# A change to a kernel

A Trainium2 kernel in raw Bass. Each change is traced through the code before it is run; then its result is given, and at the end why.

## The kernel

This version passes the check below. Parts that the changes do not touch are left out, as marked.

~~~python
import math
from collections import deque
from contextlib import ExitStack
import concourse.bass as bass
from concourse import mybir
class Item:
    def __init__(self, at, per, c, total):
        self.at, self.per, self.c, self.total = at, per, c, total
        self.index = c if at is None else at * per + c
    def of(self, ring, passes=0):
        slot = self.c % ring
        n = self.c // ring + passes * len(range(slot, self.total, ring))
# ... lines 13 to 17 left out
def run_steps(eng, per_turn, stages):
    def events(turn):
        found = []
        for order, (lag, stage, items, total, lo, hi) in enumerate(stages):
            for j in range(items):
                i = turn * items + j - lag
                if lo <= i < hi:
                    found.append((j / items, order, i, i < 4 or i == total - 1))
# ... lines 26 to 37 left out
    while t < end:
        stretch = 1
        while t + stretch < end and not kinds[t - first][1] and kinds[t + stretch - first] == kinds[t - first]:
            stretch += 1
        if stretch >= 3 and t > 0:
            with eng.Fori(t, t + stretch) as at:
# ... lines 44 to 48 left out
class Plan:
    def __init__(self, n_nodes, n_edges, part, slabs):
        block = part * slabs
        blocks = -(-n_nodes // block)
        z, spread = 4.5, 1500
# ... lines 54 to 62 left out
        while b < blocks:
            e = b + 1
            while e < blocks and before((e + 1) * block) - before(b * block) <= spread:
                e += 1
            supers.append((b, e))
# ... lines 68 to 70 left out
        for i, (b, e) in enumerate(supers):
# ... lines 72 to 76 left out
            self.tiles_of.append(t_n)
            self.slot_of.append(slot)
# ... lines 79 to 91 left out
        self.order, self.at, left, tiles, done = [], [], list(range(len(supers))), 0, 0
        total = sum(self.tiles_of)
        while left:
# ... lines 95 to 97 left out
            self.order.append(i)
# ... lines 99 to 103 left out
        for i in self.order:
            for t in range(0, self.tiles_of[i], 4):
                n = min(4, self.tiles_of[i] - t)
                q = len(self.quads)
                self.quads.append((i, self.slot_of[i] + t, t, n))
                for u in range(n):
                    lo, hi = self.bands[self.slot_of[i] + t + u]
                    for b in range(lo // block, -(-hi // block)):
                        p0, p1 = (max(lo, b * block) - b * block) // slabs, (min(hi, (b + 1) * block) - b * block) // slabs
                        use.append((place[b], q, u, b, p0, p1 - p0))
        self.last_pair, self.first_use, self.last_use = [0] * len(self.quads), [blocks] * len(self.quads), [0] * len(self.quads)
        for m, (pos, q, u, b, p0, pw) in enumerate(sorted(use)):
            self.pairs.append((q, u, b, p0, pw))
            self.pairs_at[pos].append(m)
# ... lines 118 to 121 left out
class Count:
    def __init__(self):
        self.n = 0
    def up(self, by=1):
        self.n += by
        return self.n
def gnn_kernel(nc, x, src, dst, edge_attr, w0, b0, g0, be0, w1, b1, g1, be1, mw1, mb1, mw2, mb2, out):
# ... lines 129 to 136 left out
    P, S = 128, 8
    BLOCK = P * S
    BLOCKS = -(-N // BLOCK)
# ... lines 140 to 159 left out
    X_RING, Y_RING, HOTS, QUADS, ATTRS, ROWS_P = 10, 10, 6, 12, 5, 3
# ... lines 161 to 209 left out
    with ctx:
        held.append(ctx)
# ... lines 212 to 230 left out
        with fast:
            held.append(fast)
# ... lines 233 to 243 left out
            stat_a, stat_b = sbs("stat_a", 2, [P, COLS4, 3]), sbs("stat_b", 2, [P, COLS4, 3])
            scale_a, shift_a, var_a, rstd_a, var_c = (
                sbs(n, 2, [P, COLS4]) for n in ("scale_a", "shift_a", "var_a", "rstd_a", "var_c"))
# ... lines 247 to 254 left out
            with early:
                held.append(early)
# ... lines 257 to 278 left out
            x0_f = x_f + y_f
            hid_f = [t[0:D + 1, 0:BLOCK] for t in rows_f[0:2]]
            stored, in_ready = sems("stored", 3), sems("in_ready", 4)
            x0_in, x_in_f = sems("x0_in", X_RING + Y_RING), sems("x_in_f", X_RING)
# ... lines 283 to 287 left out
            scales_done, spread_done, x_shifted, gained_f = (
                sem(n) for n in ("scales_done", "spread_done", "x_shifted", "gained_f"))
# ... lines 290 to 295 left out
        with general:
            held.append(general)
# ... lines 298 to 325 left out
            before = sb("before", [P, U, GROUP], bf16)
# ... lines 327 to 396 left out
        def all_done(eng, ring_sems, total, passes, value):
            for j, s in enumerate(ring_sems):
                eng.wait_ge(s, value * passes * len(range(j, total, len(ring_sems))))
# ... lines 400 to 415 left out
        def table_written(eng, stage):
            for j in range(3):
                eng.wait_ge(stored[j], stored_before(stage + 1, j))
# ... lines 419 to 432 left out
        def high_free(eng, turn):
            if turn >= HIGHS:
                b_layer, b_q = divmod(turn - HIGHS, QUAD_N)
                eng.wait_ge(pair_done, b_layer * PAIRS + plan.last_pair[b_q] + 1)
# ... lines 437 to 457 left out
        def fast_sync(sp):
            ring0 = len(x0_f)
            for i in range(BLOCKS + ring0):
# ... lines 461 to 466 left out
                if i < BLOCKS:
                    parts = parts_at(i)
                    sp.dma_start(x0_f[i % ring0][0:parts, :, :].rearrange("p s d -> p (s d)"),
                                 rows(x, plan.at[i], parts)).then_inc(x0_in[i % ring0], 16)
# ... lines 471 to 480 left out
                    k = i % X_RING
                    if i >= X_RING:
                        if layer == 0:
                            sp.wait_ge(kept[k], 16 * (i // X_RING))
                        else:
                            sp.wait_ge(summed_f, i - X_RING + 1)
                    parts = parts_at(i)
                    sp.dma_start(x_f[k][0:parts, :, :].rearrange("p s d -> p (s d)"),
                                 rows((x, skip)[layer], plan.at[i], parts)).then_inc(x_in_f[k], 16)
                def keep_x(i):
                    k = i % X_RING
                    parts = parts_at(i)
                    sp.wait_ge(x_shifted, i + 1)
                    sp.dma_start(rows(skip, plan.at[i], parts),
                                 x_f[k][0:parts, :, :].rearrange("p s d -> p (s d)")).then_inc(kept[k], 16)
                if layer == 1:
                    for k in range(X_RING):
                        sp.wait_ge(kept[k], 16 * len(range(k, BLOCKS, X_RING)))
                for i in range(-3, BLOCKS + lag):
                    if i + 3 < BLOCKS:
                        load_in(i + 3)
                    j = i + (2, 1)[layer]
                    if 0 <= j < BLOCKS:
                        load_x(j)
                    if layer == 0 and 0 <= i - 3 < BLOCKS:
                        keep_x(i - 3)
                    k = i - lag
                    if k >= 0:
                        if layer == 0:
                            sp.wait_ge(applied, BLOCKS + k + 1)
                        sp.wait_ge(cols_done, (layer + 1) * BATCHES + k // 4 + 1)
                        sp.dma_start(rows(to, plan.at[k]), row_slabs(k, to_w).rearrange("p s d -> p (s d)")
                                     ).then_inc(stored[k // 4 % 3], 16)
            table_written(sp, 2)
            r = None
            for i in range(-3, BLOCKS + 4):
                if i + 3 < BLOCKS:
                    k = i + 3
                    if k >= 4:
                        sp.wait_ge(skip_done, k - 3)
                    else:
                        sp.wait_ge(self_done, 2 * BLOCKS)
                    sp.dma_start(in_f[k % 4][:, 0:S * (D + 2)], rows(table2, plan.at[k])).then_inc(in_ready[k % 4], 16)
                for q in plan.quads_at[i + 2] if 0 <= i + 2 < BLOCKS else ():
                    sup, _, t, n = plan.quads[q]
                    if q >= ATTRS:
                        sp.wait_ge(messages, q - ATTRS + 1)
                    if t == 0:
                        r = sp.value_load(starts[0:1, sup:sup + 1], min_val=0, max_val=E - P * plan.tiles_of[sup])
                    sp.dma_start(attr_f[q % ATTRS][:, 0:n * D].rearrange("p (u d) -> p u d", u=n),
                                 edge_attr[ds(r + t * P, n * P), :].rearrange("(u p) d -> p u d", p=P)
                                 ).then_inc(attr_in[q % ATTRS], 16)
                if i - 4 >= 0:
                    k = i - 4
                    sp.wait_ge(out_done, k + 1)
                    parts = parts_at(k)
                    sp.dma_start(rows(out, plan.at[k], parts),
                                 y_f[k % Y_RING][0:parts, :, :].rearrange("p s d -> p (s d)")
                                 ).then_inc(out_stored[k % Y_RING], 16)
            for j in range(Y_RING):
                sp.wait_ge(out_stored[j], 16 * len(range(j, BLOCKS, Y_RING)))
        def prologue_pool(pool):
            pool.memset(ones[:, :], 1.0).then_inc(pool_set, 1)
            for i, t_n in enumerate(plan.tiles_of):
                last = pool.memset(bound[:, i:i + 1], float(E - P * t_n))
            last.then_inc(pool_set, 1)
            pool.memset(ident_f[:, :], 0.0).then_inc(pool_set, 1)
            pool.wait_ge(pool_set, SET_FILL)
            pool.affine_select(out=ident_f[:, :], in_=ident_f[:, :], compare_op=ALU.not_equal, fill=1.0,
                               base=0, pattern=[[-1, P]], channel_multiplier=1).then_inc(pool_set, 1)
            pool.memset(zeros_b[:, :], 0.0)
            pool.iota(count_p[:, :], [[1, P]], base=0, channel_multiplier=0, allow_small_or_imprecise_dtypes=True)
            pool.iota(count_c[:, :], [[1, COLS]], base=0, channel_multiplier=0, allow_small_or_imprecise_dtypes=True)
            pool.iota(node_at[:, :, :], [[1, S], [S, P]], base=0, channel_multiplier=0,
                      allow_small_or_imprecise_dtypes=True).then_inc(pool_set, 1)
            pool.memset(band_lo[:, :], 0.0)
            pool.memset(band_hi[:, :], 0.0).then_inc(pool_set, 1)
            pool.wait_ge(pool_set, SET_EMPTY)
            for slot, (lo, hi) in plan.bands.items():
                pool.memset(band_lo[:, slot:slot + 1], float(lo))
# ... lines 561 to 568 stand in the diff
                table = (table0, table1, table2)[layer]
                for q, (_, slot, _, n) in enumerate(plan.quads):
                    g, turn = quad_slot(layer, q)
                    if turn >= QUADS:
                        b_layer, b_q = divmod(turn - QUADS, QUAD_N)
                        pool.wait_ge(pair_done, b_layer * PAIRS + plan.last_pair[b_q] + 1)
                    for u in range(n):
                        pool.indirect_dma_start(
# ... lines 577 to 590 stand in the diff
            dve.memset(src_rows[:, :, :], 0).then_inc(dve_part, 1)
            dve.wait_ge(lin_in, 16)
            dve.wait_ge(pool_set, SET_ONES)
            dve.tensor_copy(dst_linf[:, :], dst_lin[:, :]).then_inc(v_step, 1)
            dve.wait_ge(v_step, step.up())
            for i, (b, _) in enumerate(plan.supers):
                if i >= 2:
                    dve.wait_ge(v_step, step.n - 1)
                dve.scalar_tensor_tensor(out=below[i % 2][:, :], in0=dst_linf[:, :], scalar=float(b * BLOCK),
                                         in1=ones[0:LIN_P, :], op0=ALU.is_lt, op1=ALU.mult,
                                         accum_out=counts[:, i:i + 1]).then_inc(v_step, 1)
                step.up()
            dve.wait_ge(v_step, step.n)
            dve.sem_inc(dve_part, 1)
            dve.wait_ge(pe_part, RANKED)
            dve.wait_ge(pool_set, SET_BOUND)
            dve.tensor_tensor(starts[:, :], ps[2][0:1, 0, 0:SUPERS], bound[:, :], ALU.min).then_inc(dve_part, 1)
            dve.wait_ge(fast_weights, 16 * 12)
            dve.tensor_scalar(w1a_f[0:D, :], w1s_f[:, :], g0c_f[:, :], None, ALU.mult)
            dve.tensor_scalar(turn_w1[:, 0:1], g0c_f[:, :], -1.0, None, ALU.mult).then_inc(dve_part, 1)
            dve.wait_ge(dst_in, 16 * SUPERS)
            dve.tensor_copy(dst_rowsf[:, :, :], dst_rows[:, :, :]).then_inc(dve_part, 1)
            dve.wait_ge(pe_part, TURNED_W1)
            dve.tensor_copy(w1a_f[D:D + 2, :], ps[3][0:2, 0, 0:D])
            dve.wait_ge(pe_part, TURNED_DST)
            dve.tensor_copy(dst_whole[:, :], ps[1][:, 0, 0:SLOTS])
            dve.tensor_copy(dst_of[:, :], ps[1][:, 0, 0:SLOTS]).then_inc(v_step, 1)
            dve.wait_ge(v_step, step.up())
            dve.tensor_scalar(part_w[:, :], dst_whole[:, :], 3, P - 1, ALU.arith_shift_right, ALU.bitwise_and)
            dve.tensor_scalar(high_w[:, :], dst_whole[:, :], 10, 3, ALU.arith_shift_right, ALU.logical_shift_left)
            dve.tensor_scalar(low_w[:, :], dst_whole[:, :], S - 1, None, ALU.bitwise_and).then_inc(v_step, 1)
            dve.wait_ge(v_step, step.up())
            dve.tensor_copy(part_fl[:, :], part_w[:, :])
            dve.tensor_tensor(col_fl[:, :], high_w[:, :], low_w[:, :], ALU.add).then_inc(v_step, 1)
            dve.wait_ge(v_step, step.up())
            dve.wait_ge(pool_set, SET_COUNTS)
            for m, (i, slot, n) in enumerate(CHUNKS):
                b, e = plan.supers[i]
                c = (e - b) * S
                if m >= 2:
                    dve.wait_ge(chunk_used, m - 1)
                dve.tensor_tensor(hot_p[m % 2][:, 0:n * P].rearrange("e (t p) -> e t p", p=P),
                                  count_p[:, :].unsqueeze(1).to_broadcast([P, n, P]),
                                  part_fl[:, slot:slot + n].unsqueeze(2).to_broadcast([P, n, P]), ALU.is_equal)
                dve.tensor_tensor(hot_c[m % 2][:, 0:n * c].rearrange("e (t c) -> e t c", c=c),
                                  count_c[:, b * S:e * S].unsqueeze(1).to_broadcast([P, n, c]),
                                  col_fl[:, slot:slot + n].unsqueeze(2).to_broadcast([P, n, c]), ALU.is_equal
                                  ).then_inc(chunk_ready, 1)
            dve.wait_ge(src_in, 16 * SUPERS)
            dve.tensor_copy(src_rowsf[:, :, :], src_rows[:, :, :]).then_inc(dve_part, 1)
            dve.wait_ge(pool_set, SET_BANDS)
            dve.tensor_tensor(above[:, :], dst_of[:, :], band_lo[:, :], ALU.is_ge)
            dve.tensor_tensor(within[:, :], dst_of[:, :], band_hi[:, :], ALU.is_lt).then_inc(v_step, 1)
            dve.wait_ge(v_step, step.up())
            dve.scalar_tensor_tensor(out=above[:, :], in0=above[:, :], scalar=1.0, in1=within[:, :], op0=ALU.mult,
                                     op1=ALU.mult, accum_out=fits[:, :]).then_inc(dve_part, 1)
            dve.wait_ge(pe_part, TURNED_SRC)
            dve.tensor_copy(src_of[:, :], ps[1][:, 1, 0:SLOTS])
            dve.wait_ge(pe_part, DEG_COUNTED)
            dve.tensor_scalar(deg_f[:, :].rearrange("p (h c) -> p h c", h=2), ps[0][:, :, 0:HALF], 1.0, None, ALU.add
                              ).then_inc(dve_part, 1)
            dve.wait_ge(root_known, 1)
            dve.reciprocal(recip_f[:, :], root_f[:, :]).then_inc(v_step, 1)
            dve.wait_ge(v_step, step.up())
            dve.tensor_tensor(sq_f[:, :], recip_f[:, :], recip_f[:, :], ALU.mult).then_inc(v_step, 1)
            dve.wait_ge(v_step, step.up())
            dve.scalar_tensor_tensor(out=root_f[:, :], in0=sq_f[:, :], scalar=-0.5, in1=deg_f[:, :],
                                     op0=ALU.mult, op1=ALU.mult).then_inc(v_step, 1)
            dve.wait_ge(v_step, step.up())
            dve.scalar_tensor_tensor(out=ds2[:, :, 0], in0=root_f[:, :], scalar=1.5, in1=recip_f[:, :],
                                     op0=ALU.add, op1=ALU.mult).then_inc(v_step, 1)
            dve.wait_ge(v_step, step.up())
            dve.tensor_tensor(ds2[:, :, 1], ds2[:, :, 0], deg_f[:, :], ALU.mult).then_inc(v_step, 1)
            dve.wait_ge(v_step, step.up())
            dve.wait_ge(pe_part, FITS_SUMMED)
            dve.tensor_scalar(in_band[:, :], ps[2][0:1, 1, 0:1], float(E), None, ALU.is_equal).then_inc(dve_part, 1)
            return step
        def fast_vector(dve, step):
            waiting = deque()
            def tick():
                if waiting and next(waiting[0], None) is None:
                    waiting.popleft()
            def rest():
                while waiting:
                    tick()
            def inverse_root(st, at, var_t, to, c):
                dve.wait_ge(v_step, at)
                dve.tensor_scalar(var_t[:, 0:c], st[:, 0:c, 2], 1.0 / D, EPS, ALU.mult, ALU.add).then_inc(v_step, 1)
                at = step.up()
                yield True
                dve.wait_ge(v_step, at)
                dve.tensor_scalar(guess_f[:, 0:c], var_t[:, 0:c].bitcast(i32), 1, None, ALU.logical_shift_right)
                yield True
                dve.tensor_scalar(neg_f[:, 0:c], var_t[:, 0:c], -0.5, None, ALU.mult).then_inc(v_step, 1)
                at = step.up()
                yield True
                dve.wait_ge(v_step, at)
                dve.tensor_scalar(power_f[0][:, 0:c], guess_f[:, 0:c], -1.0, float(ROOT_GUESS), ALU.mult, ALU.add
                                  ).then_inc(v_step, 1)
                at = step.up()
                for k in range(3):
                    y = power_f[k][:, 0:c].bitcast(fp32)
                    end = to if k == 2 else power_f[k + 1][:, 0:c].bitcast(fp32)
                    yield True
                    dve.wait_ge(v_step, at)
                    dve.tensor_tensor(square_f[:, 0:c], y, y, ALU.mult).then_inc(v_step, 1)
                    at = step.up()
                    yield True
                    dve.wait_ge(v_step, at)
                    dve.tensor_tensor(gap_f[:, 0:c], square_f[:, 0:c], neg_f[:, 0:c], ALU.mult).then_inc(v_step, 1)
                    at = step.up()
                    yield True
                    dve.wait_ge(v_step, at)
                    dve.scalar_tensor_tensor(out=end, in0=gap_f[:, 0:c], scalar=1.5, in1=y, op0=ALU.add, op1=ALU.mult
                                             ).then_inc(v_step, 1)
                    at = step.up()
                yield True
                dve.wait_ge(v_step, at)
            def batch_free(stage, n):
                if stored_before(stage, n):
                    dve.wait_ge(stored[n % 3], stored_before(stage, n))
            mean_read = {}
            def moments(st, i, tile):
                if i % 4 == 0 and id(st) in mean_read:
                    dve.wait_ge(*mean_read[id(st)])
                for s in range(0, S, 2):
                    c = i % 4 * S + s
                    last = dve.bn_stats(st[:, c:c + 2, :].rearrange("p c k -> p (c k)"),
                                        tile[:, s:s + 2, :].rearrange("p c d -> p d c"))
                    if s < S - 2:
                        tick()
                if ends_batch(i):
                    last.then_inc(v_step, 1)
                    return step.up()
                return None
            def small0(n, at):
                c, j = batch_cols(n), n % 2
                cols = slice(4 * n * S, 4 * n * S + c)
                if n >= 2:
                    dve.wait_ge(applied, 4 * n - 4)
                yield from inverse_root(stat_a[j], at, var_a[j], rstd_a[j][:, 0:c], c)
                dve.tensor_tensor(scale_a[j][:, 0:c], rstd_a[j][:, 0:c], ds2[:, cols, 0], ALU.mult).then_inc(v_step, 1)
                at = step.up()
                yield True
                dve.wait_ge(v_step, at)
# ... lines 736 to 752 stand in the diff
                g, _ = quad_slot(layer, q)
                f, turn = high_slot(layer, q)
                if layer < 2:
                    dve.wait_ge(high_done, turn + 1)
                    dve.tensor_tensor(low_f[f][:, 0:n * w], got_f[g][:, 0:n * w], high_f[f][:, 0:n * w], ALU.subtract
                                      ).then_inc(quad_split, 1)
                    tick()
                    return
                got, high, low = (t[:, 0:n * w].rearrange("p (u d) -> p u d", u=n)[:, :, 0:D]
                                  for t in (got_f[g], high_f[f], low_f[f]))
                dve.wait_ge(messages, q + 1)
                high_free(dve, turn)
                dve.tensor_scalar(high, got, 0.0, None, ALU.max).then_inc(v_step, 1)
                at = step.up()
                dve.wait_ge(v_step, at)
                dve.scalar_tensor_tensor(out=low, in0=got, scalar=0.0, in1=high, op0=ALU.max, op1=ALU.subtract
                                         ).then_inc(quad_split, 1)
            split = [set(), set(), set()]
            def one_hots(layer, i):
                for m in plan.pairs_at[i]:
                    q, u, b, p0, pw = plan.pairs[m]
                    slot, turn = hot_slot(layer, m)
                    if q not in split[layer]:
                        split[layer].add(q)
                        split_quad(layer, q)
                    if turn >= HOTS:
                        dve.wait_ge(pair_done, turn - HOTS + 1)
                    c = plan.quads[q][1] + u
                    dve.tensor_scalar(hot_view(slot, pw), node_at[:, :, 0:pw], float(b * BLOCK + p0 * S),
                                      dst_of[:, c:c + 1], ALU.add, ALU.is_equal).then_inc(hot_ready_f, 1)
                    tick()
            def small1(layer, n, at):
                c, j = batch_cols(n), n % 2
                cols = slice(4 * n * S, 4 * n * S + c)
                if n >= 2:
                    if layer == 0:
                        dve.wait_ge(applied, BLOCKS + 4 * n - 4)
                    else:
                        dve.wait_ge(normed_f, 4 * n - 4)
                else:
                    dve.wait_ge(applied, (layer + 1) * BLOCKS)
                yield from inverse_root(stat_a[j], at, var_a[j], rstd_a[j][:, 0:c], c)
                if layer == 1:
                    dve.scalar_tensor_tensor(out=shift_a[j][:, 0:c], in0=stat_a[j][:, 0:c, 1], scalar=-1.0,
                                             in1=rstd_a[j][:, 0:c], op0=ALU.mult, op1=ALU.mult).then_inc(scales_done, 1)
                    mean_read[id(stat_a[j])] = scales_done, 2 * BATCHES + n + 1
                    return
                dve.tensor_tensor(scale_a[j][:, 0:c], rstd_a[j][:, 0:c], ds2[:, cols, 0], ALU.mult
                                  ).then_inc(scales_done, 1)
                yield True
                batch_free(1, n)
                dve.wait_ge(scales_done, (layer + 1) * BATCHES + n + 1)
                dve.scalar_tensor_tensor(out=batch_rows(n, D + 3)[:, 0:c, D], in0=stat_a[j][:, 0:c, 1], scalar=1.0,
                                         in1=scale_a[j][:, 0:c], op0=ALU.mult, op1=ALU.mult).then_inc(v_step, 1)
                mean_read[id(stat_a[j])] = v_step, step.up()
                yield True
                dve.tensor_copy(batch_rows(n, D + 3)[:, 0:c, D + 1:D + 3], ds2[:, cols, :]).then_inc(cols_done, 1)
            def small2(n, at):
                c, j = batch_cols(n), n % 2
                rows_n = batch_rows(n, D + 2)
                yield from inverse_root(stat_b[j], at, var_c[j], rows_n[:, 0:c, D + 1], c)
                dve.scalar_tensor_tensor(out=rows_n[:, 0:c, D], in0=stat_b[j][:, 0:c, 1], scalar=-1.0,
                                         in1=rows_n[:, 0:c, D + 1], op0=ALU.mult, op1=ALU.mult).then_inc(cols_done, 1)
                mean_read[id(stat_b[j])] = cols_done, 2 * BATCHES + n + 1
            def shift_x(i):
                k = i % X_RING
                dve.wait_ge(x_in_f[k], 16 * (i // X_RING + 1))
                if i < X_RING:
                    dve.wait_ge(applied, BLOCKS)
                dve.tensor_tensor(x_f[k][:, :, :], x_f[k][:, :, :], shift1_f[:, :].unsqueeze(1).to_broadcast([P, S, D]),
                                  ALU.add).then_inc(x_shifted, 1)
                tick()
            for layer in range(2):
                one_hots(layer, 0)
                for i in range(BLOCKS + (3 if layer == 0 else 9)):
                    if i + 1 < BLOCKS:
                        one_hots(layer, i + 1)
                    k = i - 2
                    if 0 <= k < BLOCKS:
                        dve.wait_ge(tanh_done, layer * BLOCKS + k + 1)
                        at = moments(stat_a[k // 4 % 2], k, y_f[k % Y_RING])
                        if at:
                            waiting.append(small1(layer, k // 4, at))
                    if layer == 0 and 0 <= i - 1 < BLOCKS:
                        shift_x(i - 1)
                    if i >= BLOCKS:
                        rest()
                    k = i - 8
                    if layer == 1 and 0 <= k < BLOCKS:
# ... lines 842 to 845 left out
                        tick()
# ... lines 847 to 851 left out
                        dve.tensor_tensor(to[:, :, 0:D], y_f[k % Y_RING][:, :, :], x_f[j][:, :, :], ALU.add
                                          ).then_inc(summed_f, 1)
                        tick()
                        dve.wait_ge(summed_f, k + 1)
                        at = moments(stat_b[k // 4 % 2], k, to[:, :, 0:D])
                        if at:
                            waiting.append(small2(k // 4, at))
                rest()
            def take_messages(i):
                for q in plan.quads_at[i]:
# ... lines 862 to 866 left out
                    dve.tensor_tensor(m, m, attr_f[q % ATTRS][:, 0:n * D].rearrange("p (u d) -> p u d", u=n), ALU.add
                                      ).then_inc(messages, 1)
            def skip(i):
# ... lines 870 to 873 left out
                dve.tensor_tensor(o[:, :, :], slabs(in_f[i % 4], D + 2)[:, :, 0:D], x_f[i % X_RING][:, :, :], ALU.add
                                  ).then_inc(skip_done, 1)
            def finish(i):
# ... lines 877 to 879 left out
                dve.scalar_tensor_tensor(out=o, in0=ps[3][:, :, 0:HS], scalar=0.0, in1=o, op0=ALU.max, op1=ALU.add
# ... lines 881 to 904 left out
        def fast_scalar(act):
# ... lines 906 to 908 left out
            for i in range(BLOCKS):
                k, n = i % len(x0_f), i // 4
                to = row_slabs(i, D + 1)
                act.wait_ge(scales_done, n + 1)
                if i % 4 == 0:
                    batch_free(0, n)
                for s in range(ROWS_P, S):
                    c = i % 4 * S + s
                    act.activation(to[:, s, 0:D], x0_f[k][:, s, :], ACT.Relu, bias=shift_a[n % 2][:, c:c + 1],
                                   scale=scale_a[n % 2][:, c:c + 1])
                act.wait_ge(spread_done, i + 1)
                act.activation(to[:, 0:ROWS_P, 0:D], x0_f[k][:, 0:ROWS_P, :], ACT.Relu).then_inc(applied, 1)
# ... lines 921 to 942 left out
            def scale_rows(i):
                n = i // 4
                to, y = row_slabs(i, D + 3), y_f[i % Y_RING]
                act.wait_ge(scales_done, BATCHES + n + 1)
                if i % 4 == 0:
                    batch_free(1, n)
                for s in range(S):
                    c = i % 4 * S + s
                    last = act.activation(to[:, s, 0:D], y[:, s, :], ACT.Copy, scale=scale_a[n % 2][:, c:c + 1])
                last.then_inc(applied, 1)
            def normalize(i):
                n = i // 4
                y = y_f[i % Y_RING]
                act.wait_ge(scales_done, 2 * BATCHES + n + 1)
                for s in range(S):
                    c = i % 4 * S + s
                    last = act.activation(y[:, s, :], y[:, s, :], ACT.Identity, bias=shift_a[n % 2][:, c:c + 1],
# ... lines 960 to 1136 left out
        def general_sync(sp):
# ... lines 1138 to 1173 left out
            def one_round(r, lead):
# ... lines 1175 to 1252 left out
                if r == 2:
                    stages.append(groups(-3, load_attr))
# ... lines 1255 to 1271 left out
        def shift_x(eng):
            def stage(it):
                j, n = it.of(2)
                q, m = it.of(4)
                eng.wait_ge(d_x[q], 16 * (m + 1))
                eng.wait_ge(d_summed[j], n)
                eng.tensor_tensor(shifted[j][:, :, :], x_in[q][:, :, :],
                                  shift1[:, :].unsqueeze(1).to_broadcast([P, S, D]), ALU.add
                                  ).then_inc(d_shifted[j], 1)
            return stage
        def add_skip(eng):
            def stage(it):
                j, n = it.of(2)
                q, m = it.of(4)
                eng.wait_ge(d_relu[q], m + 1)
                eng.wait_ge(d_skip_stored[j], 16 * n)
                eng.tensor_tensor(x_plus_h[j][:, :, :], x1[q][:, :, :], wide(h_out[q], D), ALU.add
                                  ).then_inc(d_skip[j], 1)
            return stage
        def evict(eng, copy, r):
            def stage(it):
                j, n = it.of(2, r)
                eng.wait_ge(c_turned[j], n + 1)
                eng.wait_ge(c_mm[j], n)
# ... lines 1296 to 1299 left out
        def general_pool(pool):
# ... lines 1301 to 1330 left out
            def one_round(r, lead):
# ... lines 1332 to 1334 left out
                def scatter(it):
# ... lines 1336 to 1341 left out
                    for u in range(U):
                        pool.indirect_dma_start(
                            out=accums[r][:, :],
                            out_offset=bass.IndirectOffsetOnAxis(ap=row_slot[j][0:parts, u:u + 1], axis=0),
                            in_=summed[j][0:parts, u, 0:widths[r]], in_offset=None, compute_op=ALU.add
# ... lines 1347 to 1368 left out
        def general_vector(dve):
# ... lines 1370 to 1381 left out
            dve.tensor_tensor(col_f[:, :], high_i[:, :], low_i[:, :], ALU.add).then_inc(index_step, 1)
# ... lines 1383 to 1405 left out
            dve.tensor_scalar(deg[:, :].rearrange("p (h c) -> p h c", h=2), ps_turn[:, :, 0:HALF], 1.0, None,
                              ALU.add).then_inc(deg_ready, 1)
# ... lines 1408 to 1415 left out
            dve.scalar_tensor_tensor(out=dis[:, :], in0=deg[:, :], scalar=1.5, in1=dis[:, :],
                                     op0=ALU.add, op1=ALU.mult).then_inc(dis_ready, 1)
            def variance(st, m2, md, ms, md2, va, step, src_t, var_ready, passes=0):
                def stage(it):
# ... lines 1420 to 1427 left out
                    dve.tensor_tensor(m2[j][:, :], st[j][:, :, 1], st[j][:, :, 4], ALU.add)
                    dve.scalar_tensor_tensor(out=ms[j][:, :], in0=st[j][:, :, 2], scalar=EPS * D,
                                             in1=st[j][:, :, 5], op0=ALU.add, op1=ALU.add)
# ... lines 1431 to 1434 left out
                    dve.scalar_tensor_tensor(out=va[j][:, :], in0=ms[j][:, :], scalar=1.0 / D, in1=md2[j][:, :],
                                             op0=ALU.mult, op1=ALU.add).then_inc(var_ready[j], 1)
# ... lines 1437 to 1451 left out
            def apply0(it):
                j, n = it.of(4)
                dve.wait_ge(c_ab[j], 2 * n + 2)
                for i in range(ROWS_V):
                    last = dve.tensor_scalar(tanhs[j][:, i, :], x_ring[it.of(8)[0]][:, i, :], ln_a[j][:, i:i + 1],
                                             ln_b[j][:, i:i + 1], ALU.mult, ALU.add)
# ... lines 1458 to 1462 left out
            def one_round(r, lead):
# ... lines 1464 to 1473 left out
                def choose(it):
# ... lines 1475 to 1487 left out
                    dve.tensor_tensor(row_i[:, ds(it.index * U, U)], chosen[j][:, :], spare_f[:, :], ALU.add
                                      ).then_inc(e_step[j], 1)
                def take_rows(it):
# ... lines 1491 to 1494 left out
                    dve.tensor_scalar(row_slot[j][:, :], row_i[:, ds(it.index * U, U)], 0.0, None, ALU.add
                                      ).then_inc(e_rows[j], 1)
                def add_attr(it):
# ... lines 1498 to 1503 left out
                    dve.tensor_tensor(message[j][0:parts, :, :], got[q][0:parts, :, 0:D], attr[j][0:parts, :, :],
                                      ALU.add).then_inc(e_sum[j], 1)
# ... lines 1506 to 1509 left out
                if r == 0:
                    edge_stages.append(groups(-2, choose))
                edge_stages.append(groups(-1, take_rows))
                if r == 2:
                    edge_stages.append(groups(-2, add_attr))
# ... lines 1515 to 1554 left out
                def add_residual(it):
# ... lines 1556 to 1562 left out
                    dve.tensor_tensor(x1[q][:, :, :], gained[j][:, :, :], shifted[j][:, :, :], ALU.add
# ... lines 1564 to 1574 left out
                def finish(it):
# ... lines 1576 to 1582 left out
                    dve.scalar_tensor_tensor(
                        out=h_out[j][:, h * HS:(h + 1) * HS], in0=ps_out[1][:, h, 0:HS], scalar=0.0,
                        in1=x_in[j][:, :, :].rearrange("p s d -> p (s d)")[:, h * HS:(h + 1) * HS],
                        op0=ALU.max, op1=ALU.add).then_inc(m_out[h], 1)
# ... lines 1587 to 1790 left out
        def either(eng, fast_path, general_path):
            eng.wait_ge(dve_part, FLAGGED)
            flag = eng.value_load(in_band[0:1, 0:1], min_val=0, max_val=1)
            with eng.If(flag > 0):
                fast_path()
            with eng.Else():
# ... lines 1797 to 1819 left out
def kernel(**inputs):
# ... lines 1821 to 1825 left out
    for name in _INS:
        a = np.ascontiguousarray(inputs[name])
        arrays[f"in_{name}"] = a
        args.append(nc.dram_tensor(f"in_{name}", a.shape, mybir.dt.from_np(a.dtype), kind="ExternalInput").ap())
    x = inputs["x"]
    args.append(nc.dram_tensor("out_0", x.shape, mybir.dt.float32, kind="ExternalOutput").ap())
    gnn_kernel(nc, *args)
    return run_bass_kernel_spmd(nc, [arrays], core_ids=[0]).results[0]["out_0"]
~~~

## The check

Each version is built for the chip and then run in the instruction-level simulator with its race detector on. The run must end, and the outputs must be finite and agree with the reference within bounds. A version can fail by a data race, a semaphore race, a deadlock, NaN or inf, wrong values, a read of memory that it has not written, or a refusal by the build. The simulator fills memory that was never written with NaN and refuses most reads of bytes that still belong to an earlier tile.

## Change 1, to the kernel above

~~~diff
--- before.py
+++ after.py
@@ -561,8 +561,6 @@
                 last = pool.memset(band_hi[:, slot:slot + 1], float(hi))
             last.then_inc(pool_set, 1)
         def fast_pool(pool):
-            for i in range(BLOCKS):
-                spread(pool, i)
             for layer in range(3):
                 table_written(pool, layer)
                 w = (D + 1, D + 3, D + 2)[layer]
@@ -577,14 +575,6 @@
                             out=got_f[g][:, u * w:(u + 1) * w], out_offset=None, in_=table[:, :],
                             in_offset=bass.IndirectOffsetOnAxis(ap=src_of[:, slot + u:slot + u + 1], axis=0)
                         ).then_inc(quad_in[g], 16)
-        def spread(eng, i):
-            k, j = i % len(x0_f), i // 4 % 2
-            eng.wait_ge(scales_done, i // 4 + 1)
-            for s in range(ROWS_P):
-                c = i % 4 * S + s
-                last = eng.tensor_scalar(x0_f[k][:, s, :], x0_f[k][:, s, :], scale_a[j][:, c:c + 1],
-                                         shift_a[j][:, c:c + 1], ALU.mult, ALU.add)
-            last.then_inc(spread_done, 1)
         def prologue_vector(dve):
             step = Count()
             dve.memset(dst_rows[:, :, :], -1)
@@ -736,17 +726,35 @@
                 dve.scalar_tensor_tensor(out=shift_a[j][:, 0:c], in0=stat_a[j][:, 0:c, 1], scalar=-1.0,
                                          in1=scale_a[j][:, 0:c], op0=ALU.mult, op1=ALU.mult).then_inc(scales_done, 1)
                 mean_read[id(stat_a[j])] = scales_done, n + 1
+                spreads.up()
                 yield True
                 batch_free(0, n)
                 dve.tensor_copy(batch_rows(n, D + 1)[:, 0:c, D], ds2[:, cols, 1]).then_inc(cols_done, 1)
-            for i in range(BLOCKS):
-                k, n = i % len(x0_f), i // 4
-                dve.wait_ge(x0_in[k], 16 * (i // len(x0_f) + 1))
-                at = moments(stat_a[n % 2], i, x0_f[k])
-                tick()
-                tick()
-                if at:
-                    waiting.append(small0(n, at))
+            spreads = Count()
+            def spread(i):
+                k, j = i % len(x0_f), i // 4 % 2
+                while waiting and spreads.n <= i // 4:
+                    tick()
+                dve.wait_ge(scales_done, i // 4 + 1)
+                for s in range(ROWS_P):
+                    c = i % 4 * S + s
+                    last = dve.tensor_scalar(x0_f[k][:, s, :], x0_f[k][:, s, :], scale_a[j][:, c:c + 1],
+                                             shift_a[j][:, c:c + 1], ALU.mult, ALU.add)
+                    tick()
+                last.then_inc(spread_done, 1)
+            for i in range(BLOCKS + 6):
+                if i < BLOCKS:
+                    k, n = i % len(x0_f), i // 4
+                    dve.wait_ge(x0_in[k], 16 * (i // len(x0_f) + 1))
+                    at = moments(stat_a[n % 2], i, x0_f[k])
+                    tick()
+                    tick()
+                    if at:
+                        waiting.append(small0(n, at))
+                else:
+                    rest()
+                if i >= 6:
+                    spread(i - 6)
             rest()
             def split_quad(layer, q):
                 n, w = plan.quads[q][3], (D + 1, D + 3, D + 2)[layer]
~~~

### Trace

1. The hunks in order.
 - Hunk 1: `fast_pool` loses its loop `for i in range(BLOCKS): spread(pool, i)`. The gathers that follow stay.
 - Hunk 2: the Pool version of `spread` goes. It waited on `scales_done`, rewrote `x0_f[k][:, 0:ROWS_P]`, and raised `spread_done`.
 - Hunk 3: `small0` gains `spreads.up()` after it emits `shift_a`. A DVE `spread(i)` appears, with a `while` and three `tick()` calls. The block loop becomes `range(BLOCKS + 6)`, with `rest()` from `i = BLOCKS` on and `spread(i - 6)` at the end of a trip.

2. Removed waits. Pool loses only `wait_ge(scales_done, i // 4 + 1)`, and its first gather is still behind `table_written(pool, 0)`, which waits on `stored`. Those stores sit behind work that needs `applied`, whose final increments need `spread_done`. No gather becomes free to run early from the printed lines.

3. Operands of the new instruction. It is a `tensor_scalar` in SBUF with two [P, 1] scalars, `scale_a` and `shift_a`, both from one `sbs` list and so of one dtype. It is the same instruction that Pool issued, and DVE accepts it. No PSUM is involved.

4. Does `spread` read `scale_a`/`shift_a` before they are written? The Trainium skill's VectorE page says that consecutive DVE instructions can read stale data without a semaphore. Here `dve.wait_ge(scales_done, i // 4 + 1)` follows the emission of `shift_a` with its increment, and that instruction came after a `v_step` wait on `scale_a`. The read is covered.

5. Does the in-place write hit `x0_f` while `bn_stats` still reads it? `small0(n)` begins with `wait_ge(v_step, at)`, where `at` is the last `bn_stats` of batch n, and `scales_done` n + 1 comes after that. Ordered.

6. Can `small0(n)` overwrite `scale_a[n % 2]` while `spread` or ACT reads batch n - 2? It first waits `applied >= 4n - 4`. ACT raises `applied` for a block only after `act.wait_ge(spread_done, i + 1)`, so all readers of batch n - 2 are through. The data is safe. That same wait, however, now depends on DVE's own later instructions, so its position in the DVE stream has to be traced.

7. Condition for progress. `applied` reaches 4n - 4 only if blocks 0 to 4n - 5 are applied, hence `spread_done >= 4n - 4`, hence `spread(4n - 5)` must be complete before the first `next` of `small0(n)` in the stream. DVE issues in order, so an unmet wait stops every later spread.

8. Regular batches. `small0(n)` is appended at i = 4n + 3, after the two ticks. The earliest tick that can start it is inside `spread(4n - 3)` of the same trip. `spread(4n - 4)` was emitted a trip earlier, so `spread_done` can reach 4n - 3. With n = 2: append at i = 11, tick inside `spread(5)`, need `applied >= 4`, blocks 0 to 3 spread. This holds.

9. How many ticks does a `small0` take? In `inverse_root` the yields are one after `var`, one after `guess_f`, one after `neg_f`, three for each of three rounds, and one at the end, 13 in all. `small0` adds one after `scale_a` and one after `spreads.up()`, making 15. The sixteenth `next` emits the `tensor_copy` and pops the entry. A full trip has 3 ticks in `moments` (s = 0, 2, 4), 2 after it and 3 in `spread`, so 8.

10. The `while` in `spread`. For block i = 4n it runs at trip 4n + 6, long after `small0(n)` of trip 4n + 3 has had over 16 ticks. For a full batch it normally adds nothing, and no starvation arises from it.

11. The last, short batch. `ends_batch` is not printed; `batch_cols(n)` and `k // 4` imply that it is also true at i = BLOCKS - 1, because the final columns need scales as well. Let n be the last batch.
 - BLOCKS = 4n + 4: as in step 8, good.
 - BLOCKS = 4n + 3: append at trip 4n + 2, tick inside `spread(4n - 4)`; spreads 0 to 4n - 5 are already out. Good.
 - BLOCKS = 4n + 2: append at trip 4n + 1, followed by `spread(4n - 5)`. `small0(n - 1)` was appended at trip 4n - 1. It got 3 ticks there, 8 at trip 4n, and 3 + 2 at trip 4n + 1 before the append: exactly 16, so it is popped. The first tick of `spread(4n - 5)`, after s = 0, then starts `small0(n)` and emits `wait_ge(applied, 4n - 4)`. The instruction that carries `spread_done` for block 4n - 5 is s = 2, behind that wait.
 - BLOCKS = 4n + 1: append at trip 4n. At trip BLOCKS `rest()` runs ahead of `spread(4n - 5)`, so the wait stands before it at the latest.

12. With numbers for BLOCKS = 98, n = 24: `small0(23)` ends on the second tick after `moments` of i = 97. `small0(24)` is appended and `spread(91)` begins. After its s = 0, DVE waits for `applied >= 92`. ACT, at block 91, waits for `spread_done >= 92`, which needs s = 2 of `spread(91)`. Neither moves. Before the change Pool raised `spread_done` independently of this DVE wait.

13. Which residue applies? N is not printed. The partial block handling (`parts_at`) shows that N need not be a multiple of 1024. `ps[0][:, :, 0:HALF]` puts the degree columns in two parts, which would be needed when COLS = 8 * BLOCKS passes the 512 fp32 of a PSUM bank, so BLOCKS above 64. A size such as 100000 gives BLOCKS = 98, residue 2; 50000 gives 49, residue 1. Both stop. Residues 0 and 3 would run through.

14. Remaining places. `x0_f` has 20 slots; its reload wait is left out, but spreads trail by 6, so a reload tied to `applied` has room. `moments` waits on `mean_read` values of already emitted instructions. `guess_f` and `power_f` are used only by the front entry of `waiting`. `spread_done` has DVE as its only writer now. None of these fails.

15. Weighing. Data ordering holds throughout. The only fault is the circular wait in step 11, certain on any schedule if BLOCKS % 4 is 1 or 2 and absent otherwise. The likely sizes fall in the bad residues, so the forecast is a hang near the end of the first DVE phase, with the unseen N as the main doubt.

Verdict before the run: it deadlocks (chance of passing: 27 in 100).

### Result

The version deadlocked.

~~~text
DeadlockException: Deadlock detected!
simulate(): machine quiescent with 22 timeline(s) still parked — deadlock:
  Core 0: ACT waits for DVE, DVE waits for ACT.
  The program has branches, so an instruction said to be still to come may never run.
  Core 0: ACT is stuck at I-30165 (Activation, kernel.py:928): spread_done (Sem195) is 91 and must be >= 92. DVE I-14655 (TensorScalarPtr, kernel.py:741) would add 
~~~

## Trying a fix

Steps 11 and 12 found it. In the message, which is cut at DVE's increment, ACT sees `spread_done` at 91 and needs 92; likely `spread(91)` sits behind `small0(24)`'s wait `applied >= 92`. That wait must follow `spread(4n - 5)`, and an early `rest()` must not force it.

~~~diff
--- before.py
+++ after.py
@@ -718,4 +718,6 @@
                 cols = slice(4 * n * S, 4 * n * S + c)
                 if n >= 2:
+                    while spread_out.n < 4 * n - 4:
+                        yield True
                     dve.wait_ge(applied, 4 * n - 4)
                 yield from inverse_root(stat_a[j], at, var_a[j], rstd_a[j][:, 0:c], c)
@@ -732,4 +734,5 @@
                 dve.tensor_copy(batch_rows(n, D + 1)[:, 0:c, D], ds2[:, cols, 1]).then_inc(cols_done, 1)
             spreads = Count()
+            spread_out = Count()
             def spread(i):
                 k, j = i % len(x0_f), i // 4 % 2
@@ -743,4 +746,5 @@
                     tick()
                 last.then_inc(spread_done, 1)
+                spread_out.up()
             for i in range(BLOCKS + 6):
                 if i < BLOCKS:
@@ -752,6 +756,4 @@
                     if at:
                         waiting.append(small0(n, at))
-                else:
-                    rest()
                 if i >= 6:
                     spread(i - 6)
~~~

The `applied` wait of `small0(n)` is emitted only once blocks 0 to 4n - 5 are spread, whatever the length of the last batch. Full batches keep their order. Without `rest()` in the tail, ticks and the `while` in `spread` still emit the last scales in time. An endless loop at build is excluded, since block 4n needs only earlier spreads. A later fault hidden by the deadlock is the remaining risk. Chance of passing: 87 in 100.

The patched version passed the check.

The pass confirms that the deadlock is gone; the patched version was not run on a chip. The patch cures the fault and keeps the spreading on DVE. It gives up draining `waiting` by `rest()` from trip BLOCKS on. No run tested a hunk alone, and only one length of the last batch was run, one block or two. "Full batches keep their order" fails for a full last batch, and for the full batch before a last batch of one block: their instructions can now come later among the tail's spreads. The number of blocks rests on left-out lines.

## Why change 1 failed

For n >= 2, `small0(n)` waits on `applied`, which ACT raises only behind `spread_done`. The rule is that an in-order queue must issue an increment before any wait of its own that depends on it.

It comes from the code and from the Trainium skill's PSUM page, by which VectorE's queue is strict FIFO: a chip would hang in the failing version too. Before the change, Pool's independent queue protected this wait.

The trace in hindsight. Steps 11 and 12 decided it. The counts recompute: 16 `next` calls, 8 ticks per full trip, 3 + 8 + 5 = 16 before the append.

Step 5 is false in "`small0(n)` begins with `wait_ge(v_step, at)`": for n >= 2 it begins with `wait_ge(applied, 4n - 4)`, and the `v_step` wait follows. Its ordering conclusion stands. Step 10's "over 16 ticks" is false for n = 0: trips 3 to 5 issue no spread, so `small0(0)` has had only 15 ticks when `spread(0)` starts in trip 6. The fifteenth `next` is the one that runs `spreads.up()`, so the `while` still adds nothing there. Step 15's "certain on any schedule if BLOCKS % 4 is 1 or 2" is false below nine blocks, where the last batch has n < 2 and `small0` has no `applied` wait.

Steps 2 and 14 lean partly on left-out lines (the table0 stores, the `x0_f` reload). Step 13 guessed N. The message fits 97 blocks as well as 98: with 97, `rest()` would start the wait after `spread(90)`. The pass of the patched version does not tell them apart, since its gate serves both. Either way the residue is a bad one. The patched version passed the whole check, so no second fault showed.

To carry over. When work moves from one engine's queue to another that also holds a wait fed by that work, run the interleaving by hand through the short last batch, and check that every increment from the wait's own queue on which it depends, directly or through another engine, is issued before it. Count generator ticks down to the instruction.
